# A change to a kernel

A Trainium2 kernel in raw Bass. Each change is traced through the code before it is run; then its result is given, and at the end why.

## The inputs

From the reference program:

~~~python
kernel_name = 'mk_adj_resnorm_d2_adj_r2_2b12ed'
_drawn_inputs = setup_inputs
def setup_inputs(seed: int=0):
    np.random.seed(seed)
    _w = jnp.asarray
    def _rec_inputs():
        import jax
        import jax.numpy as jnp
        _gk = jax.random.key(seed)
        x = -0.000929 + 1 * jax.random.normal(jax.random.fold_in(_gk, 1), (2048, 128), jnp.float32)
        _w = (1.0 + jnp.arange(2048, dtype=jnp.float32)) ** (-0.5)
        _w = _w / _w.mean()
        _pij = jnp.clip(0.000976562 * _w[:, None] * _w[None, :], 0.0, 1.0)
        _a = jax.random.uniform(jax.random.fold_in(_gk, 2), (2048, 2048)) < _pij
        _a = jnp.logical_or(_a, jnp.eye(2048, dtype=bool))
        _af = _a.astype(jnp.float32)
        _af = _af * jax.random.uniform(jax.random.fold_in(_gk, 3), (2048, 2048), jnp.float32, 0.05, 1)
        adj = _af
        return (x, adj)
    x, adj = _rec_inputs()
    def _L0_gnn_setup():
        import jax, jax.numpy as jnp
        import numpy as np
        N = 4096
        D = 128
        key = jax.random.key(seed)
        kx, ka, kw1, kw2 = jax.random.split(key, 4)
        x = jax.random.normal(kx, (N, D), dtype=jnp.float32)
        A = jax.random.uniform(ka, (N, N), dtype=jnp.float32)
        s = 0.05
        W1 = jax.random.normal(kw1, (D, D), dtype=jnp.float32) * s
        b1 = jnp.zeros((D,), dtype=jnp.float32)
        W2 = jax.random.normal(kw2, (D, D), dtype=jnp.float32) * s
        b2 = jnp.zeros((D,), dtype=jnp.float32)
        return {'x': x, 'A': A, 'W1': W1, 'b1': b1, 'W2': W2, 'b2': b2}
    _L0_gnn_all = _L0_gnn_setup()
    _L0_gnn_in = {k: v for k, v in _L0_gnn_all.items() if k in ('W1', 'b1', 'W2', 'b2')}
    del _L0_gnn_all
    def _L1_gnn_setup():
        import jax, jax.numpy as jnp
        import numpy as np
        N = 4096
        F_IN = 128
        FILTERS = 128
        EDGE_PROB = 0.004
        key = jax.random.key(seed)
        k_x, k_a, k_w1, k_w2, k_w3 = jax.random.split(key, 5)
        x = jax.random.normal(k_x, (N, F_IN), dtype=jnp.float32)
        A = (jax.random.uniform(k_a, (N, N)) < EDGE_PROB).astype(jnp.float32)
        scale = 1.0 / np.sqrt(F_IN)
        W1 = jax.random.normal(k_w1, (F_IN, FILTERS), dtype=jnp.float32) * scale
        W2 = jax.random.normal(k_w2, (F_IN, FILTERS), dtype=jnp.float32) * scale
        W3 = jax.random.normal(k_w3, (F_IN, FILTERS), dtype=jnp.float32) * scale
        return {'x': x, 'A': A, 'W1': W1, 'W2': W2, 'W3': W3}
    _L1_gnn_all = _L1_gnn_setup()
    _L1_gnn_in = {k: v for k, v in _L1_gnn_all.items() if k in ('W1', 'W2', 'W3')}
    del _L1_gnn_all
    return {'x': x, 'adj': adj, 'L0_gnn_W1': _L0_gnn_in['W1'], 'L0_gnn_b1': _L0_gnn_in['b1'], 'L0_gnn_W2': _L0_gnn_in['W2'], 'L0_gnn_b2': _L0_gnn_in['b2'], 'L1_gnn_W1': _L1_gnn_in['W1'], 'L1_gnn_W2': _L1_gnn_in['W2'], 'L1_gnn_W3': _L1_gnn_in['W3']}
def setup_inputs(seed=0):
    import zlib
    import numpy as np
    out = dict(_drawn_inputs(seed))
    spreads = {'L0_gnn_b1': (0.0, 0.1), 'L0_gnn_b2': (0.0, 0.1)}
    factors = {}
    for name, (base, spread) in spreads.items():
        noise = np.random.default_rng([zlib.crc32(name.encode()), seed]).standard_normal(out[name].shape)
        drawn = base * np.exp(spread * noise) if base else spread * noise
        out[name] = jnp.asarray(drawn.astype(out[name].dtype))
    for name, factor in factors.items():
        out[name] = (out[name] * factor).astype(out[name].dtype)
    return out
~~~

## The kernel

This version passes the check below.

~~~python
from contextlib import ExitStack
import concourse.bass as bass
from concourse import mybir
P = 128
N = 2048
D = 128
TILES = N // P
CHUNK = 512
CHUNKS = N // CHUNK
TPC = CHUNK // P
HOPS = 5
NORMED = (1, 4)
POST_AT = 2
EPS = 1e-5
F32 = mybir.dt.float32
ALU = mybir.AluOpType
ACT = mybir.ActivationFunctionType
W1, W2, V1, V2, V3, B1, B2 = 0, D, 2 * D, 3 * D, 4 * D, 5 * D, 5 * D + 1
PARAMS = 5 * D + 2
NORM_STEPS = 5
def graph_layers(nc: bass.Bass, a_t, x_t, x_rows, params, out_rows):
    with ExitStack() as ctx:
        def sb(name, shape, dt=F32):
            return ctx.enter_context(nc.sbuf_tensor(name, shape, dt))
        def psum(name, shape, dt=F32):
            return ctx.enter_context(nc.psum_tensor(name, shape, dt))
        def sem(name):
            return ctx.enter_context(nc.semaphore(name))
        adj = sb("adj", [P, CHUNKS, TILES, CHUNK])
        nodes = sb("nodes", [P, TILES, D])
        operand = sb("operand", [P, 2, TILES, D])
        xt = sb("xt", [P, N])
        par = sb("par", [P, PARAMS])
        ident = sb("ident", [P, P])
        chunk_t = sb("chunk_t", [P, CHUNK])
        stats = sb("stats", [P, TPC, 6])
        moments = sb("moments", [P, TPC, 2])
        deviation = sb("deviation", [P, TPC])
        rstd = sb("rstd", [P, TPC])
        sums = psum("sums", [P, CHUNKS, CHUNK])
        turned = psum("turned", [P, TPC, D])
        weighted = psum("weighted", [P, TPC, D])
        adj_in = [sem(f"adj_in{j}") for j in range(CHUNKS)]
        x_t_in = sem("x_t_in")
        x_in = sem("x_in")
        params_in = sem("params_in")
        ident_zero = sem("ident_zero")
        ident_ready = sem("ident_ready")
        chunk_summed = sem("chunk_summed")
        chunk_evacuated = sem("chunk_evacuated")
        post_multiplied = sem("post_multiplied")
        taken_over = sem("taken_over")
        first_multiplied = sem("first_multiplied")
        residual_added = sem("residual_added")
        norm_step = sem("norm_step")
        deviation_ready = sem("deviation_ready")
        out_stored = sem("out_stored")
        block = ctx.enter_context(nc.Block())
        def groups_of(hop, c):
            return operand[:, hop % 2, bass.ts(c, TPC), :]
        @block.sync
        def _(sp):
            sp.dma_start(par[:], params).then_inc(params_in, 16)
            sp.dma_start(xt[:], x_t).then_inc(x_t_in, 16)
            for c in range(CHUNKS):
                for j in range(TILES // TPC):
                    if c >= 1:
                        sp.wait_ge(adj_in[j], 16 * c)
                    sp.dma_start(adj[:, c, j * TPC:(j + 1) * TPC, :],
                                 a_t[c, :, j * TPC:(j + 1) * TPC, :]).then_inc(adj_in[j], 16)
                if c == 0:
                    sp.dma_start(nodes[:], x_rows).then_inc(x_in, 16)
            for c in range(CHUNKS):
                sp.wait_ge(norm_step, (CHUNKS + c + 1) * NORM_STEPS)
                sp.dma_start(out_rows[:, c * TPC:(c + 1) * TPC, :],
                             nodes[:, c * TPC:(c + 1) * TPC, :]).then_inc(out_stored, 16)
            sp.wait_ge(out_stored, 16 * CHUNKS)
        @block.gpsimd
        def _(pool):
            nc.gpsimd.memset(ident[:], 0.0).then_inc(ident_zero, 1)
            pool.wait_ge(ident_zero, 1)
            nc.gpsimd.affine_select(out=ident[:], in_=ident[:], compare_op=ALU.not_equal, fill=1.0, base=0,
                                    pattern=[[-1, P]], channel_multiplier=1).then_inc(ident_ready, 1)
        @block.tensor
        def _(pe):
            def post(hop, c):
                g = hop * CHUNKS + c
                pe.wait_ge(chunk_evacuated, g + 1)
                pe.wait_ge(taken_over, CHUNKS + g)
                for t in range(TPC):
                    tile = chunk_t[:, t * P:(t + 1) * P]
                    if hop in (1, 2, 3):
                        last = nc.tensor.transpose(turned[:, t, :], tile, ident[:])
                    if hop != 1:
                        w = {0: W2, 2: V1, 3: V2, 4: V3}[hop]
                        last = nc.tensor.matmul(weighted[:, t, :], tile, par[:, w:w + D], start=True, stop=True)
                last.then_inc(post_multiplied, 1)
            def chunk(hop, c, before):
                for k in range(TILES):
                    if hop == 0 and k % TPC == 0:
                        pe.wait_ge(adj_in[k // TPC], 16 * c + 16)
                    if isinstance(c, int) and c == 0 and k % TPC == 0:
                        pe.wait_ge(taken_over, hop * CHUNKS + k // TPC + 1)
                    if k == POST_AT and before:
                        post(*before)
                    last = nc.tensor.matmul(sums[:, c, :], operand[:, hop % 2, k, :], adj[:, c, k, :],
                                            start=(k == 0), stop=(k == TILES - 1))
                last.then_inc(chunk_summed, 1)
            pe.wait_ge(params_in, 16)
            pe.wait_ge(x_t_in, 16)
            for g in range(CHUNKS):
                for t in range(TPC):
                    last = nc.tensor.matmul(sums[:, g, t * D:(t + 1) * D], xt[:, (g * TPC + t) * P:(g * TPC + t + 1) * P],
                                            par[:, W1:W1 + D], start=True, stop=True)
                last.then_inc(first_multiplied, 1)
            pe.wait_ge(ident_ready, 1)
            for hop in range(HOPS):
                chunk(hop, 0, (hop - 1, CHUNKS - 1) if hop else None)
                with pe.Fori(1, CHUNKS) as c:
                    chunk(hop, c, (hop, c - 1))
            post(HOPS - 1, CHUNKS - 1)
        @block.scalar
        def _(act):
            def deviations(n):
                act.wait_ge(norm_step, n * NORM_STEPS + 3)
                nc.scalar.activation(deviation[:], moments[:, :, 1], ACT.Sqrt).then_inc(deviation_ready, 1)
            def chunk(hop, c):
                g = hop * CHUNKS + c
                act.wait_ge(chunk_summed, g + 1)
                if hop == 0:
                    nc.scalar.activation(chunk_t[:], sums[:, c, :], ACT.Relu, bias=par[:, B1:B1 + 1]
                                         ).then_inc(chunk_evacuated, 1)
                elif hop == 1:
                    nc.scalar.activation(chunk_t[:], sums[:, c, :], ACT.Relu, bias=par[:, B2:B2 + 1]
                                         ).then_inc(chunk_evacuated, 1)
                    deviations(c)
                else:
                    nc.scalar.activation(chunk_t[:], sums[:, c, :], ACT.Copy).then_inc(chunk_evacuated, 1)
                if hop == HOPS - 1:
                    deviations(CHUNKS + c)
            for hop in range(HOPS):
                with act.Fori(0, CHUNKS) as c:
                    chunk(hop, c)
        @block.vector
        def _(dve):
            def normalise(n, c):
                step = n * NORM_STEPS
                for t in range(TPC):
                    last = nc.vector.bn_stats(stats[:, t, :], nodes[:, bass.ds(c * TPC + t, 1), :])
                last.then_inc(norm_step, 1)
                dve.wait_ge(norm_step, step + 1)
                for t in range(TPC):
                    last = nc.vector.bn_aggr(moments[:, t, :], stats[:, t, :])
                last.then_inc(norm_step, 1)
                dve.wait_ge(norm_step, step + 2)
                nc.vector.tensor_scalar(moments[:, :, 1], moments[:, :, 1], EPS, None, ALU.add).then_inc(norm_step, 1)
                dve.wait_ge(deviation_ready, n + 1)
                nc.vector.reciprocal(rstd[:], deviation[:]).then_inc(norm_step, 1)
                dve.wait_ge(norm_step, step + 4)
                for t in range(TPC):
                    tile = nodes[:, bass.ds(c * TPC + t, 1), :]
                    last = nc.vector.tensor_scalar(tile, tile, moments[:, t, 0:1], rstd[:, t:t + 1],
                                                   ALU.subtract, ALU.mult)
                last.then_inc(norm_step, 1)
            def chunk(hop, c):
                g = hop * CHUNKS + c
                group = nodes[:, bass.ts(c, TPC), :]
                laid = operand[:, (hop + 1) % 2, bass.ts(c, TPC), :]
                dve.wait_ge(post_multiplied, g + 1)
                if hop == 0:
                    nc.vector.tensor_copy(laid, weighted[:]).then_inc(taken_over, 1)
                elif hop == 1:
                    nc.vector.tensor_tensor(group, turned[:], group, ALU.add).then_inc(residual_added, 1)
                    dve.wait_ge(residual_added, c + 1)
                    normalise(c, c)
                    dve.wait_ge(norm_step, (c + 1) * NORM_STEPS)
                    nc.vector.tensor_copy(laid, group).then_inc(taken_over, 1)
                elif hop < HOPS - 1:
                    nc.vector.tensor_copy(laid, turned[:])
                    nc.vector.scalar_tensor_tensor(group, weighted[:], 1.0 / 3.0, group, ALU.mult, ALU.add
                                                   ).then_inc(taken_over, 1)
                else:
                    nc.vector.scalar_tensor_tensor(group, weighted[:], 1.0 / 3.0, group, ALU.mult, ALU.add
                                                   ).then_inc(taken_over, 1)
                    dve.wait_ge(taken_over, CHUNKS + g + 1)
                    normalise(c + CHUNKS, c)
            for g in range(CHUNKS):
                dve.wait_ge(first_multiplied, g + 1)
                nc.vector.tensor_copy(operand[:, 0, g * TPC:(g + 1) * TPC, :], sums[:, g, :]).then_inc(taken_over, 1)
            dve.wait_ge(x_in, 16)
            for hop in range(HOPS):
                if hop in NORMED:
                    for c in range(CHUNKS):
                        chunk(hop, c)
                else:
                    with dve.Fori(0, CHUNKS) as c:
                        chunk(hop, c)
def kernel(x, adj, L0_gnn_W1, L0_gnn_b1, L0_gnn_W2, L0_gnn_b2, L1_gnn_W1, L1_gnn_W2, L1_gnn_W3):
    import numpy as np
    import concourse.bacc as bacc
    from concourse.bass_utils import run_bass_kernel_spmd
    x, adj = np.asarray(x), np.asarray(adj)
    arrays = {
        "a_t": adj.reshape(CHUNKS, CHUNK, TILES, P).transpose(0, 3, 2, 1),
        "x_t": x.T,
        "x_rows": x.reshape(TILES, P, D).transpose(1, 0, 2),
        "params": np.concatenate([np.asarray(L0_gnn_W1), np.asarray(L0_gnn_W2), np.asarray(L1_gnn_W1),
                                  np.asarray(L1_gnn_W2), np.asarray(L1_gnn_W3),
                                  np.asarray(L0_gnn_b1)[:, None], np.asarray(L0_gnn_b2)[:, None]], axis=1),
    }
    arrays = {name: np.ascontiguousarray(a) for name, a in arrays.items()}
    nc = bacc.Bacc("TRN2", target_bir_lowering=False, num_devices=1)
    ins = [nc.dram_tensor(name, a.shape, F32, kind="ExternalInput").ap() for name, a in arrays.items()]
    out_rows = nc.dram_tensor("out_rows", (P, TILES, D), F32, kind="ExternalOutput").ap()
    graph_layers(nc, *ins, out_rows)
    r = run_bass_kernel_spmd(nc, [arrays], core_ids=[0])
    return np.asarray(r.results[0]["out_rows"]).transpose(1, 0, 2).reshape(N, D)
~~~

## The check

Each version is built for the chip and then run in the instruction-level simulator with its race detector on. The run must end, and the outputs must be finite and agree with the reference within bounds. A version can fail by a data race, a semaphore race, a deadlock, NaN or inf, wrong values, a read of memory that it has not written, or a refusal by the build. The simulator fills memory that was never written with NaN and refuses most reads of bytes that still belong to an earlier tile.

## Change 1, to the kernel above

~~~diff
--- before.py
+++ after.py
@@ -8,16 +8,25 @@
 CHUNK = 512
 CHUNKS = N // CHUNK
 TPC = CHUNK // P
+GROUPS = 4
+STREAMED = TILES // GROUPS - 1
+BLOCKS = GROUPS * STREAMED
+RING = 4
 HOPS = 5
 NORMED = (1, 4)
+WEIGHTED = (0, 2, 3, 4)
+TURNED = (1, 2, 3)
 POST_AT = 2
+EVACUATE_AT = RING
+NORM_STEPS = 5
 EPS = 1e-5
+assert BLOCKS % RING == 0 and TPC == GROUPS == CHUNKS
 F32 = mybir.dt.float32
+F32R = mybir.dt.float32r
 ALU = mybir.AluOpType
 ACT = mybir.ActivationFunctionType
 W1, W2, V1, V2, V3, B1, B2 = 0, D, 2 * D, 3 * D, 4 * D, 5 * D, 5 * D + 1
 PARAMS = 5 * D + 2
-NORM_STEPS = 5
 def graph_layers(nc: bass.Bass, a_t, x_t, x_rows, params, out_rows):
     with ExitStack() as ctx:
         def sb(name, shape, dt=F32):
@@ -26,10 +35,14 @@
             return ctx.enter_context(nc.psum_tensor(name, shape, dt))
         def sem(name):
             return ctx.enter_context(nc.semaphore(name))
-        adj = sb("adj", [P, CHUNKS, TILES, CHUNK])
+        adj = sb("adj", [P, CHUNKS, BLOCKS, CHUNK])
+        resident_high = sb("resident_high", [P, CHUNKS, GROUPS, CHUNK], F32R)
+        resident_low = sb("resident_low", [P, CHUNKS, GROUPS, CHUNK], F32R)
+        ring_high = sb("ring_high", [P, RING, CHUNK], F32R)
+        ring_low = sb("ring_low", [P, RING, CHUNK], F32R)
+        operand_high = sb("operand_high", [P, 2, TILES, D], F32R)
+        operand_low = sb("operand_low", [P, 2, TILES, D], F32R)
         nodes = sb("nodes", [P, TILES, D])
-        operand = sb("operand", [P, 2, TILES, D])
-        xt = sb("xt", [P, N])
         par = sb("par", [P, PARAMS])
         ident = sb("ident", [P, P])
         chunk_t = sb("chunk_t", [P, CHUNK])
@@ -37,39 +50,52 @@
         moments = sb("moments", [P, TPC, 2])
         deviation = sb("deviation", [P, TPC])
         rstd = sb("rstd", [P, TPC])
+        xt = nodes[:].rearrange("p t d -> p (t d)")
+        staged = nodes[:].rearrange("p (j t) d -> p j (t d)", j=GROUPS)
         sums = psum("sums", [P, CHUNKS, CHUNK])
         turned = psum("turned", [P, TPC, D])
         weighted = psum("weighted", [P, TPC, D])
-        adj_in = [sem(f"adj_in{j}") for j in range(CHUNKS)]
+        adj_in = [sem(f"adj_in{j}") for j in range(GROUPS)]
         x_t_in = sem("x_t_in")
         x_in = sem("x_in")
         params_in = sem("params_in")
         ident_zero = sem("ident_zero")
         ident_ready = sem("ident_ready")
+        high_ready = sem("high_ready")
+        low_ready = sem("low_ready")
+        block_used = sem("block_used")
+        resident_high_ready = sem("resident_high_ready")
+        resident_low_ready = sem("resident_low_ready")
+        first_multiplied = sem("first_multiplied")
         chunk_summed = sem("chunk_summed")
         chunk_evacuated = sem("chunk_evacuated")
         post_multiplied = sem("post_multiplied")
+        operand_high_ready = sem("operand_high_ready")
         taken_over = sem("taken_over")
-        first_multiplied = sem("first_multiplied")
+        products_added = sem("products_added")
         residual_added = sem("residual_added")
         norm_step = sem("norm_step")
         deviation_ready = sem("deviation_ready")
         out_stored = sem("out_stored")
         block = ctx.enter_context(nc.Block())
-        def groups_of(hop, c):
-            return operand[:, hop % 2, bass.ts(c, TPC), :]
         @block.sync
         def _(sp):
+            sp.dma_start(xt, x_t).then_inc(x_t_in, 16)
             sp.dma_start(par[:], params).then_inc(params_in, 16)
-            sp.dma_start(xt[:], x_t).then_inc(x_t_in, 16)
             for c in range(CHUNKS):
-                for j in range(TILES // TPC):
+                for j in range(GROUPS):
+                    k = j * (STREAMED + 1)
                     if c >= 1:
-                        sp.wait_ge(adj_in[j], 16 * c)
-                    sp.dma_start(adj[:, c, j * TPC:(j + 1) * TPC, :],
-                                 a_t[c, :, j * TPC:(j + 1) * TPC, :]).then_inc(adj_in[j], 16)
-                if c == 0:
-                    sp.dma_start(nodes[:], x_rows).then_inc(x_in, 16)
+                        sp.wait_ge(adj_in[j], 32 * c)
+                    sp.dma_start(adj[:, c, j * STREAMED:(j + 1) * STREAMED, :],
+                                 a_t[c, :, k:k + STREAMED, :]).then_inc(adj_in[j], 16)
+                    if c == 0 and j == 0:
+                        sp.wait_ge(first_multiplied, CHUNKS)
+                    if c >= 1:
+                        sp.wait_ge(resident_low_ready, (c - 1) * GROUPS + j + 1)
+                    sp.dma_start(staged[:, j, :], a_t[c, :, k + STREAMED, :]).then_inc(adj_in[j], 16)
+            sp.wait_ge(resident_low_ready, CHUNKS * GROUPS)
+            sp.dma_start(nodes[:], x_rows).then_inc(x_in, 16)
             for c in range(CHUNKS):
                 sp.wait_ge(norm_step, (CHUNKS + c + 1) * NORM_STEPS)
                 sp.dma_start(out_rows[:, c * TPC:(c + 1) * TPC, :],
@@ -87,30 +113,49 @@
                 g = hop * CHUNKS + c
                 pe.wait_ge(chunk_evacuated, g + 1)
                 pe.wait_ge(taken_over, CHUNKS + g)
+                if hop in (3, 4):
+                    pe.wait_ge(products_added, (hop - 3) * CHUNKS + c + CHUNKS)
                 for t in range(TPC):
                     tile = chunk_t[:, t * P:(t + 1) * P]
-                    if hop in (1, 2, 3):
+                    if hop in TURNED:
                         last = nc.tensor.transpose(turned[:, t, :], tile, ident[:])
-                    if hop != 1:
+                    if hop in WEIGHTED:
                         w = {0: W2, 2: V1, 3: V2, 4: V3}[hop]
                         last = nc.tensor.matmul(weighted[:, t, :], tile, par[:, w:w + D], start=True, stop=True)
                 last.then_inc(post_multiplied, 1)
             def chunk(hop, c, before):
+                g = hop * CHUNKS + c
                 for k in range(TILES):
-                    if hop == 0 and k % TPC == 0:
-                        pe.wait_ge(adj_in[k // TPC], 16 * c + 16)
-                    if isinstance(c, int) and c == 0 and k % TPC == 0:
-                        pe.wait_ge(taken_over, hop * CHUNKS + k // TPC + 1)
+                    j, i = k // (STREAMED + 1), k % (STREAMED + 1)
+                    if isinstance(c, int) and i == 0:
+                        pe.wait_ge(taken_over, hop * CHUNKS + j + 1)
                     if k == POST_AT and before:
                         post(*before)
-                    last = nc.tensor.matmul(sums[:, c, :], operand[:, hop % 2, k, :], adj[:, c, k, :],
-                                            start=(k == 0), stop=(k == TILES - 1))
+                    y_high, y_low = operand_high[:, hop % 2, k, :], operand_low[:, hop % 2, k, :]
+                    out = sums[:, c, :]
+                    if i < STREAMED:
+                        n = j * STREAMED + i
+                        a_high, a_low = ring_high[:, n % RING, :], ring_low[:, n % RING, :]
+                        pe.wait_ge(high_ready, g * BLOCKS + n + 1)
+                    else:
+                        a_high, a_low = resident_high[:, c, j, :], resident_low[:, c, j, :]
+                        if hop == 0:
+                            pe.wait_ge(resident_high_ready, c * GROUPS + j + 1)
+                    nc.tensor.matmul(out, y_high, a_high, start=(k == 0), stop=False)
+                    nc.tensor.matmul(out, y_low, a_high, start=False, stop=False)
+                    if i < STREAMED:
+                        pe.wait_ge(low_ready, g * BLOCKS + n + 1)
+                    elif hop == 0:
+                        pe.wait_ge(resident_low_ready, c * GROUPS + j + 1)
+                    last = nc.tensor.matmul(out, y_high, a_low, start=False, stop=(k == TILES - 1))
+                    if i < STREAMED:
+                        last.then_inc(block_used, 1)
                 last.then_inc(chunk_summed, 1)
             pe.wait_ge(params_in, 16)
             pe.wait_ge(x_t_in, 16)
             for g in range(CHUNKS):
-                for t in range(TPC):
-                    last = nc.tensor.matmul(sums[:, g, t * D:(t + 1) * D], xt[:, (g * TPC + t) * P:(g * TPC + t + 1) * P],
+                for t in range(g * TPC, (g + 1) * TPC):
+                    last = nc.tensor.matmul(sums[:, g, t % TPC * D:(t % TPC + 1) * D], xt[:, t * P:(t + 1) * P],
                                             par[:, W1:W1 + D], start=True, stop=True)
                 last.then_inc(first_multiplied, 1)
             pe.wait_ge(ident_ready, 1)
@@ -121,80 +166,140 @@
             post(HOPS - 1, CHUNKS - 1)
         @block.scalar
         def _(act):
+            def evacuate(hop, c):
+                act.wait_ge(chunk_summed, hop * CHUNKS + c + 1)
+                if hop <= 1:
+                    b = (B1, B2)[hop]
+                    nc.scalar.activation(chunk_t[:], sums[:, c, :], ACT.Relu, bias=par[:, b:b + 1]
+                                         ).then_inc(chunk_evacuated, 1)
+                else:
+                    nc.scalar.activation(chunk_t[:], sums[:, c, :], ACT.Copy).then_inc(chunk_evacuated, 1)
             def deviations(n):
                 act.wait_ge(norm_step, n * NORM_STEPS + 3)
                 nc.scalar.activation(deviation[:], moments[:, :, 1], ACT.Sqrt).then_inc(deviation_ready, 1)
-            def chunk(hop, c):
+            def operand_tiles(hop, c):
+                if hop == 1:
+                    act.wait_ge(norm_step, (c + 1) * NORM_STEPS)
+                    source = nodes[:, bass.ts(c, TPC), :]
+                else:
+                    act.wait_ge(post_multiplied, hop * CHUNKS + c + 1)
+                    source = weighted[:] if hop == 0 else turned[:]
+                nc.scalar.activation(operand_high[:, (hop + 1) % 2, bass.ts(c, TPC), :], source, ACT.Copy
+                                     ).then_inc(operand_high_ready, 1)
+            def chunk(hop, c, before):
                 g = hop * CHUNKS + c
-                act.wait_ge(chunk_summed, g + 1)
-                if hop == 0:
-                    nc.scalar.activation(chunk_t[:], sums[:, c, :], ACT.Relu, bias=par[:, B1:B1 + 1]
-                                         ).then_inc(chunk_evacuated, 1)
-                elif hop == 1:
-                    nc.scalar.activation(chunk_t[:], sums[:, c, :], ACT.Relu, bias=par[:, B2:B2 + 1]
-                                         ).then_inc(chunk_evacuated, 1)
-                    deviations(c)
-                else:
-                    nc.scalar.activation(chunk_t[:], sums[:, c, :], ACT.Copy).then_inc(chunk_evacuated, 1)
-                if hop == HOPS - 1:
-                    deviations(CHUNKS + c)
+                for n in range(BLOCKS):
+                    if before:
+                        if n == EVACUATE_AT:
+                            evacuate(*before)
+                        if n == 6 and before[0] in (0, 2, 3):
+                            operand_tiles(*before)
+                        if n == 9 and before[0] in NORMED:
+                            deviations(before[1] + (CHUNKS if before[0] == 4 else 0))
+                        if n == 11 and before[0] == 1:
+                            operand_tiles(*before)
+                    j, i = n // STREAMED, n % STREAMED
+                    if hop == 0 and i == 0:
+                        act.wait_ge(adj_in[j], 32 * c + 32)
+                    if before or n >= RING:
+                        act.wait_ge(block_used, g * BLOCKS + n - RING + 1)
+                    nc.scalar.activation(ring_high[:, n % RING, :], adj[:, c, n, :], ACT.Copy).then_inc(high_ready, 1)
+                    if hop == 0 and i == STREAMED - 1:
+                        nc.scalar.activation(resident_high[:, c, j, :], staged[:, j, :], ACT.Copy
+                                             ).then_inc(resident_high_ready, 1)
+            for g in range(CHUNKS):
+                act.wait_ge(first_multiplied, g + 1)
+                nc.scalar.activation(operand_high[:, 0, g * TPC:(g + 1) * TPC, :], sums[:, g, :], ACT.Copy
+                                     ).then_inc(operand_high_ready, 1)
             for hop in range(HOPS):
-                with act.Fori(0, CHUNKS) as c:
-                    chunk(hop, c)
+                chunk(hop, 0, (hop - 1, CHUNKS - 1) if hop else None)
+                with act.Fori(1, CHUNKS) as c:
+                    chunk(hop, c, (hop, c - 1))
+            evacuate(HOPS - 1, CHUNKS - 1)
+            deviations(2 * CHUNKS - 1)
         @block.vector
         def _(dve):
-            def normalise(n, c):
-                step = n * NORM_STEPS
+            def residual(c):
+                group = nodes[:, c * TPC:(c + 1) * TPC, :]
+                dve.wait_ge(post_multiplied, CHUNKS + c + 1)
+                nc.vector.tensor_tensor(group, turned[:], group, ALU.add).then_inc(residual_added, 1)
+            def add_products(hop, c):
+                group = nodes[:, bass.ts(c, TPC), :]
+                dve.wait_ge(post_multiplied, hop * CHUNKS + c + 1)
+                added = nc.vector.scalar_tensor_tensor(group, weighted[:], 1.0 / 3.0, group, ALU.mult, ALU.add)
+                added.then_inc(taken_over if hop == HOPS - 1 else products_added, 1)
+            def norm_stats(hop, c):
+                n = c if hop == 1 else c + CHUNKS
+                if hop == 1:
+                    dve.wait_ge(residual_added, c + 1)
+                else:
+                    dve.wait_ge(taken_over, (hop + 1) * CHUNKS + c + 1)
                 for t in range(TPC):
-                    last = nc.vector.bn_stats(stats[:, t, :], nodes[:, bass.ds(c * TPC + t, 1), :])
+                    last = nc.vector.bn_stats(stats[:, t, :], nodes[:, c * TPC + t, :])
                 last.then_inc(norm_step, 1)
-                dve.wait_ge(norm_step, step + 1)
+            def norm_moments(hop, c):
+                n = c if hop == 1 else c + CHUNKS
+                dve.wait_ge(norm_step, n * NORM_STEPS + 1)
                 for t in range(TPC):
                     last = nc.vector.bn_aggr(moments[:, t, :], stats[:, t, :])
                 last.then_inc(norm_step, 1)
-                dve.wait_ge(norm_step, step + 2)
+                dve.wait_ge(norm_step, n * NORM_STEPS + 2)
                 nc.vector.tensor_scalar(moments[:, :, 1], moments[:, :, 1], EPS, None, ALU.add).then_inc(norm_step, 1)
+            def norm_apply(hop, c):
+                n = c if hop == 1 else c + CHUNKS
                 dve.wait_ge(deviation_ready, n + 1)
                 nc.vector.reciprocal(rstd[:], deviation[:]).then_inc(norm_step, 1)
-                dve.wait_ge(norm_step, step + 4)
+                dve.wait_ge(norm_step, n * NORM_STEPS + 4)
                 for t in range(TPC):
-                    tile = nodes[:, bass.ds(c * TPC + t, 1), :]
+                    tile = nodes[:, c * TPC + t, :]
                     last = nc.vector.tensor_scalar(tile, tile, moments[:, t, 0:1], rstd[:, t:t + 1],
                                                    ALU.subtract, ALU.mult)
                 last.then_inc(norm_step, 1)
-            def chunk(hop, c):
+            def operand_tiles(hop, c):
+                dve.wait_ge(operand_high_ready, (hop + 1) * CHUNKS + c + 1)
+                high, low = (o[:, (hop + 1) % 2, bass.ts(c, TPC), :] for o in (operand_high, operand_low))
+                source = {0: weighted[:], 1: nodes[:, bass.ts(c, TPC), :]}.get(hop, turned[:])
+                nc.vector.tensor_tensor(low, source, high.bitcast(F32), ALU.subtract).then_inc(taken_over, 1)
+            def post_step(n, hop, c):
+                if hop == 1:
+                    {6: residual, 7: lambda c: norm_stats(1, c), 8: lambda c: norm_moments(1, c),
+                     9: lambda c: norm_apply(1, c), 11: lambda c: operand_tiles(1, c)}.get(n, lambda c: None)(c)
+                elif hop == 4:
+                    {6: add_products, 7: norm_stats, 8: norm_moments, 9: norm_apply}.get(n, lambda h, c: None)(4, c)
+                elif n == 6:
+                    operand_tiles(hop, c)
+                elif n == 9 and hop >= 2:
+                    add_products(hop, c)
+            def chunk(hop, c, before):
                 g = hop * CHUNKS + c
-                group = nodes[:, bass.ts(c, TPC), :]
-                laid = operand[:, (hop + 1) % 2, bass.ts(c, TPC), :]
-                dve.wait_ge(post_multiplied, g + 1)
-                if hop == 0:
-                    nc.vector.tensor_copy(laid, weighted[:]).then_inc(taken_over, 1)
-                elif hop == 1:
-                    nc.vector.tensor_tensor(group, turned[:], group, ALU.add).then_inc(residual_added, 1)
-                    dve.wait_ge(residual_added, c + 1)
-                    normalise(c, c)
-                    dve.wait_ge(norm_step, (c + 1) * NORM_STEPS)
-                    nc.vector.tensor_copy(laid, group).then_inc(taken_over, 1)
-                elif hop < HOPS - 1:
-                    nc.vector.tensor_copy(laid, turned[:])
-                    nc.vector.scalar_tensor_tensor(group, weighted[:], 1.0 / 3.0, group, ALU.mult, ALU.add
-                                                   ).then_inc(taken_over, 1)
+                for n in range(BLOCKS):
+                    if before:
+                        post_step(n, *before)
+                    j, i = n // STREAMED, n % STREAMED
+                    dve.wait_ge(high_ready, g * BLOCKS + n + 1)
+                    nc.vector.tensor_tensor(ring_low[:, n % RING, :], adj[:, c, n, :],
+                                            ring_high[:, n % RING, :].bitcast(F32), ALU.subtract).then_inc(low_ready, 1)
+                    if hop == 0 and i == STREAMED - 1:
+                        dve.wait_ge(resident_high_ready, c * GROUPS + j + 1)
+                        nc.vector.tensor_tensor(resident_low[:, c, j, :], staged[:, j, :],
+                                                resident_high[:, c, j, :].bitcast(F32), ALU.subtract
+                                                ).then_inc(resident_low_ready, 1)
+            for g in range(CHUNKS):
+                dve.wait_ge(operand_high_ready, g + 1)
+                high, low = (o[:, 0, g * TPC:(g + 1) * TPC, :] for o in (operand_high, operand_low))
+                nc.vector.tensor_tensor(low, sums[:, g, :], high.bitcast(F32), ALU.subtract).then_inc(taken_over, 1)
+            for hop in range(HOPS):
+                if hop == 1:
+                    dve.wait_ge(x_in, 16)
+                chunk(hop, 0, (hop - 1, CHUNKS - 1) if hop else None)
+                if hop in NORMED:
+                    for c in range(1, CHUNKS):
+                        chunk(hop, c, (hop, c - 1))
                 else:
-                    nc.vector.scalar_tensor_tensor(group, weighted[:], 1.0 / 3.0, group, ALU.mult, ALU.add
-                                                   ).then_inc(taken_over, 1)
-                    dve.wait_ge(taken_over, CHUNKS + g + 1)
-                    normalise(c + CHUNKS, c)
-            for g in range(CHUNKS):
-                dve.wait_ge(first_multiplied, g + 1)
-                nc.vector.tensor_copy(operand[:, 0, g * TPC:(g + 1) * TPC, :], sums[:, g, :]).then_inc(taken_over, 1)
-            dve.wait_ge(x_in, 16)
-            for hop in range(HOPS):
-                if hop in NORMED:
-                    for c in range(CHUNKS):
-                        chunk(hop, c)
-                else:
-                    with dve.Fori(0, CHUNKS) as c:
-                        chunk(hop, c)
+                    with dve.Fori(1, CHUNKS) as c:
+                        chunk(hop, c, (hop, c - 1))
+            for n in range(BLOCKS):
+                post_step(n, HOPS - 1, CHUNKS - 1)
 def kernel(x, adj, L0_gnn_W1, L0_gnn_b1, L0_gnn_W2, L0_gnn_b2, L1_gnn_W1, L1_gnn_W2, L1_gnn_W3):
     import numpy as np
     import concourse.bacc as bacc
@@ -209,7 +314,7 @@
                                   np.asarray(L0_gnn_b1)[:, None], np.asarray(L0_gnn_b2)[:, None]], axis=1),
     }
     arrays = {name: np.ascontiguousarray(a) for name, a in arrays.items()}
-    nc = bacc.Bacc("TRN2", target_bir_lowering=False, num_devices=1)
+    nc = bacc.Bacc("TRN2", target_bir_lowering=False, num_devices=1, dynamic_dma_scratch_size=1024)
     ins = [nc.dram_tensor(name, a.shape, F32, kind="ExternalInput").ap() for name, a in arrays.items()]
     out_rows = nc.dram_tensor("out_rows", (P, TILES, D), F32, kind="ExternalOutput").ap()
     graph_layers(nc, *ins, out_rows)
~~~

### Trace

1. The hunks, in order.
- Constants: GROUPS=4, STREAMED=16/4-1=3, BLOCKS=12, RING=4, EVACUATE_AT=4. The assert needs 12%4==0 and 4==4==4, which holds.
- Buffers: `adj` shrinks to 12 tiles per chunk. `resident_high/low`, `ring_high/low` and `operand_high/low` are added in F32R. `xt` and `staged` become views of `nodes`.
- Semaphores: `high_ready`, `low_ready`, `block_used`, `resident_*_ready`, `operand_high_ready` and `products_added` are added.
- SP: two loads per (c, j) increment `adj_in[j]`; `x_rows` is loaded last.
- PE: three products per tile, plus a new wait in `post` on `products_added`.
- ACT: splits out the high parts, and interleaves evacuation, deviations and operand tiles by n.
- DVE: computes the low parts, with post work spread over n.
- Builder: `dynamic_dma_scratch_size=1024`.

2. Space per partition, in bytes: adj 4·12·512·4=98304; residents 65536; rings 16384; operands 32768; nodes 8192; par 2568; ident 512; chunk_t 2048; stats 96, moments 32, deviation 16, rstd 16. The sum is 226472. The active size is 229376; less 1024 of scratch, if that argument counts bytes per partition, 228352 remains. That leaves 1880, enough for small padding. PSUM stays at 4+1+1 banks.

3. Are the aliases of `nodes` ordered? `xt` is read by the first matmuls; SP has `sp.wait_ge(first_multiplied, CHUNKS)` before the first `staged` load, and later loads follow that wait in SP's program. Refill at c=1, j=0 waits `resident_low_ready` 1. DVE posts that after `resident_high_ready`, so both readers are done. `x_rows` waits for 16=4·4. DVE waits `x_in` before hop 1. These views are closed.

4. `adj_in[j]` is shared by two loads in flight. The Trainium skill warns that a shared DMA semaphore can reach an intermediate count from either load. ACT waits `32 * c + 32`, the full total of all loads issued so far, and SP issues the next pair only after `32 * c`. No partial count is relied on.

5. Ring reuse: ACT writes block n after `block_used` g·12+n-3. At g=0, n=4 that is 1; at g=1, n=0 it is 9, meaning block 8 of the previous chunk, which shared slot 0; at g=19, n=11 it is 19·12+8=236. The increment sits on the third matmul, which waits `low_ready`, so DVE's read of the high slot is also finished. The skill states that matmuls complete in program order, so the first two products are covered as well. DVE writes the low slot only after `high_ready`, which lies behind ACT's wait.

6. Could ACT and PE lock at evacuation? At n=0..3 ACT fills four slots, the last needing `block_used` g·12. At n=4 it evacuates once the previous `chunk_summed` arrives. PE runs k=0,1 on blocks 0 and 1, then `post` finds `chunk_evacuated`. ACT at n=6 waits `post_multiplied`, which needs only those two blocks. Hop 1: DVE does residual at 6, statistics at 7, moments at 8; ACT's deviations at 9 feed DVE's apply at 9, and ACT's operand copy at 11 follows it. The wait at k=12 in chunk(2,0) needs taken_over 12, from DVE's n=11. ACT reaches n=11 after `block_used` for block 6 of that chunk, and PE has blocks 0..8 before k=12. No cycle arises here.

7. Are the initial splits and operand halves ordered? `sums[g]` is read by ACT, then by DVE after `operand_high_ready`, and PE overwrites it only after `taken_over` counts 1 to 4. `taken_over` gains 4 initially and 4 per hop, so hop h, group j waiting for 4h+j+1 matches. The half (hop+1)%2 was last read by hop-1, complete before `chunk_summed` of hop.

8. Operand legality: ACT and DVE write F32R to SBUF, a 4-byte dtype; both tensor operands of each matmul are F32R. Each DVE subtraction has at most one PSUM input. The skill does not give builder rules for the F32R operands of these instructions beyond this. The dropped fourth product, low times low, is second order.

9. `weighted` reuse in hop 2: `post(2, c)` has no products wait. PE reaches it after chunk (2,c), whose block 9 low part DVE issued behind `add_products(2, c-1)`. The skill calls VectorE's queue strict FIFO, so that later `low_ready` stands behind the read.

10. The new wait: `pe.wait_ge(products_added, (hop - 3) * CHUNKS + c + CHUNKS)` for hops 3 and 4. Who increments it? Only `added.then_inc(taken_over if hop == HOPS - 1 else products_added, 1)`. Calls come at n==9 for hops 2 and 3, and at n==6 for hop 4. Hop 2 gives 4 and hop 3 gives 4; hop 4 has hop == HOPS-1 and goes to `taken_over`. The maximum is therefore 8.

11. Waits by value: post(3,0) needs 4, given by hop 2 (its last at n=9 of chunk (3,0)). post(3,3) needs 7: 4 plus three from hop 3. post(4,0) needs 4+0+4=8, reached by add_products(3,3) in chunk (4,0), n=9. post(4,1), issued in chunk(4,2) at k=2, needs 4+1+4=9. Post(4,3) would need 11. Can any other increment supply the ninth? `add_products(4, 0)` runs in chunk (4,1) and increments `taken_over`; no other line names the semaphore in an increment. The ninth never arrives.

12. Consequence: PE stops inside chunk (4,2) at k=2. ACT evacuates (4,1), then runs until block 6, where it needs `block_used` for block 2, which PE never computes. DVE stops at n=6 waiting `post_multiplied` 18. SP waits for `norm_step` of the second output chunk, which cannot arrive. Every engine with work left is held.

13. Remaining places: `chunk_t` overwrites follow `post_multiplied`, directly or through the norm waits; `moments` and `deviation` keep their step counts. `turned` and `weighted` occupy separate banks, so ACT's read of one and DVE's read of the other do not collide.

14. Weighing: space is tight but fits, and the ring and alias orders close. The wait for 9 against a maximum of 8 is certain on every schedule, and no earlier race was found. The forecast is a hang in the last hop, at PE's post of its second chunk.

Verdict before the run: it deadlocks (chance of passing: 3 in 100).

### Result

The version deadlocked.

~~~text
DeadlockException: Deadlock detected!
simulate(): machine quiescent with 33 timeline(s) still parked — deadlock:
  core 0 I-116: parked on SemWait { wait: SyncWait { sync_type: semaphore, id: 122, ant_name: Some("norm_step"), wait_mode: sem_ge_imm, wait_value: Some(30), wait_reg: None }, receive_overhead_ns: 0 }
  core 0 I-1246: parked on SemWait { wait: SyncWait { sync_type: semaphore, id: 120, ant_name: Some("products_added"), wait_mode: sem_ge_reg, wait_value: None, wait_reg: Some("PE_tmp_1243") }, receive_overhead_ns: 29 }
  core 0 I-3194: parked on SemWait { wait: SyncWait { sync_type: semaphore, id: 117, ant_name: Some("post_multiplied"), wait_mode: sem_ge_imm, wait_value: Some(18), wait_reg: None }, receive_overhead_ns: 7 }
[cut]
~~~

## Trying a fix

Step 11 found this: the register-valued `products_added` wait is post(4,1)'s, needing 9 against at most 8; `post_multiplied` 18 and `norm_step` 30 wait behind it. The message is cut. Hop 4 needs the fixed count 8; its own additions are covered by PE's `taken_over` wait.

~~~diff
--- before.py
+++ after.py
@@ -115,5 +115,5 @@
                 pe.wait_ge(taken_over, CHUNKS + g)
                 if hop in (3, 4):
-                    pe.wait_ge(products_added, (hop - 3) * CHUNKS + c + CHUNKS)
+                    pe.wait_ge(products_added, c + CHUNKS if hop == 3 else 2 * CHUNKS)
                 for t in range(TPC):
                     tile = chunk_t[:, t * P:(t + 1) * P]
~~~

Hop 3 keeps its counts 4 to 7. Hop 4 waits for 8, which add_products(3, 3) supplies before `weighted` is overwritten. For c of 1 to 3, `taken_over` 20 + c counts add_products(4, c - 1), so each overwrite stays ordered. No buffer grows. What remains is unseen ground: the last posts, the output stores, and the values of the high and low products against the bounds. Chance of passing: 87 in 100.

The patched version passed the check.

The pass confirms that the fixed count 8 can be met and that the last posts, the stores and the values hold; the patched version was not run on a chip. The patch cures the fault: `products_added` orders the first hop-4 overwrite of `weighted`, and `taken_over` the later ones. It gives up no overlap and no part of the change. The run does not show whether hop 4's wait for 8 is needed. No other printed wait has the same slip.

## Why change 1 failed

The rule is arithmetic in the code: a `wait_ge` above the sum of all increments that can reach its semaphore never ends. Before the change, the additions of hops 2 to 4 all incremented `taken_over`, and `post` waited for it at `CHUNKS + g`, a count that grew in step in every hop and covered the previous read of `weighted`. A chip would hang too (not run).

The trace in hindsight. The forecast was right, by the real cause. Steps 10 and 11 decided it, and step 12's predictions for DVE and SP match the message.

Step 8 is false in "both tensor operands of each matmul are F32R": that holds for the three products in `chunk`, but the `weighted` matmuls take `chunk_t` and `par`, and the first matmuls take `xt` and `par`, all F32. Nothing in the verdict rests on it.

The other numbers recount, including 226472 bytes and 1880 left. Step 2 guessed the scratch unit, but the build accepted the layout. The patched version's pass settles the doubts about space and cycles on the path that the simulator ran, the last hop included.

To carry over. When a change splits one semaphore's increments between two names by loop index, total the increments of each name over all iterations and compare that with the largest value waited for, the last hop included.
